# A change to a kernel

A Trainium2 kernel in Tile for eight cores. Each change is traced through the code before it is run; then its result is given, and at the end why.

## The inputs

From the reference program:

~~~python
kernel_name = 'mk_adaln_ffn_d1_seqx_r2_428bd9'
~~~

The reference program's inputs, by name, type and shape, before any split over the cores:

~~~text
x: bfloat16 [32, 128, 2048]
cond_128: bfloat16 [32, 128]
L0_cond_W0: bfloat16 [128, 128]
L0_cond_b0: bfloat16 [128]
L0_cond_W1: bfloat16 [128, 128]
L0_cond_b1: bfloat16 [128]
L0_cond_W2: bfloat16 [128, 8]
L0_cond_b2: bfloat16 [8]
L0_cond_weight: bfloat16 [8, 128, 128, 1]
L0_cond_bias_k: bfloat16 [8, 128]
L0_ffn_W_base: bfloat16 [2048, 2048]
L0_ffn_b_base: bfloat16 [2048]
L0_ffn_W_router: bfloat16 [8, 2048]
L0_ffn_b_router: bfloat16 [8]
L0_ffn_lora_A: bfloat16 [8, 2048, 16]
L0_ffn_lora_B: bfloat16 [8, 16, 2048]
~~~

## The kernel

This version passes the check below.

~~~python
import concourse.bass as bass
import concourse.tile as tile
from concourse import mybir
from concourse.libnrt import PhysicalAddress, logical_to_physical_core_id, get_dma_mask_from_physical
BF = mybir.dt.bfloat16
F32 = mybir.dt.float32
ALU = mybir.AluOpType
ACT = mybir.ActivationFunctionType
AX = mybir.AxisListType
ET = mybir.EngineType
RANKS = [list(range(8))]
S8 = ("core_a", "core_b", "hbm")
def input_shard_spec():
    return {
        "x": (S8, None, None),
        "cond_128": (S8, None),
        "L0_ffn_W_base": (None, S8),
        "L0_ffn_W_router": (None, S8),
        "L0_ffn_lora_A": (None, S8, None),
    }
def kernel(tc, ins, outs):
    nc = tc.nc
    out = outs[0]
    x = ins["x"]
    W = ins["L0_ffn_W_base"]
    NB, P, D = 4, 128, 2048
    NK = 16
    NL = 136
    DEP = mybir.DependencyInfo(mybir.DependencyClass.Sync, mybir.DependencyReason.DATA)
    from contextlib import ExitStack
    es = ExitStack()
    cst = es.enter_context(tc.sbuf_pool(name="cst", bufs=1))
    big = es.enter_context(tc.sbuf_pool(name="big", bufs=1))
    wrk = es.enter_context(tc.sbuf_pool(name="wrk", bufs=2))
    wrk1 = es.enter_context(tc.sbuf_pool(name="wrk1", bufs=1))
    pacc = es.enter_context(tc.psum_pool(name="pacc", bufs=4))
    py = es.enter_context(tc.psum_pool(name="py", bufs=2))
    pl = es.enter_context(tc.psum_pool(name="pl", bufs=1))
    ms = ExitStack()
    ms.enter_context(tc.manual_schedule())
    ident = cst.tile([P, P], BF, name="ident")
    zc = cst.tile([P, 1], F32, name="zc")
    nc.vector.memset(zc[:], 0.0)
    b2r = cst.tile([P, 8], BF, name="b2r")
    nc.vector.memset(b2r[:], 0.0)
    ones4 = cst.tile([P, NB], BF, name="ones4")
    nc.vector.memset(ones4[:], 1.0)
    one0 = cst.tile([P, P], BF, name="one0")
    nc.vector.memset(one0[:], 0.0)
    nc.vector.memset(one0[0:1, :], 1.0)
    condT = cst.tile([P, NB], BF, name="condT")
    w0 = cst.tile([P, P], BF, name="w0")
    b0 = cst.tile([P, 1], BF, name="b0")
    w1 = cst.tile([P, P], BF, name="w1")
    b1 = cst.tile([P, 1], BF, name="b1")
    w2 = cst.tile([P, 8], BF, name="w2")
    bks = cst.tile([P, P], BF, name="bks")
    br = cst.tile([P, 8], BF, name="br")
    wk = cst.tile([P, 8, P], BF, name="wk")
    wr = cst.tile([8, 256], BF, name="wr")
    lb = cst.tile([P, D], BF, name="lb")
    bb = cst.tile([P, D], BF, name="bb")
    wn_all = big.tile([P, 16, 256], BF, name="wn_all")
    wn = [wn_all[:, a0:a0 + n, :] for a0, n in ((0, 2), (2, 2), (4, 4), (8, 4), (12, 4))]
    xb = [big.tile([P, D], BF, name=f"x{b}") for b in range(NB)]
    WID = (256, 256 + NL, 512, 512, 512)
    OFF = (0, 256, 512, 1024, 1536)
    send_all = big.tile([P, 2 * sum(WID)], BF, name="send_all")
    send = [send_all[:, 2 * sum(WID[:i]):2 * sum(WID[:i + 1])].rearrange("p (k c) -> p k c", k=2) for i in range(5)]
    WT = [big.tile([P, NK, 256 if i == 1 else w], BF, name=f"WT{i}") for i, w in enumerate(WID)]
    WTr = big.tile([P, NK, NL], BF, name="WTr")
    send1 = send_all[:, 2 * WID[0]:2 * WID[0] + 2 * WID[1]]
    send[1] = send1[:, 0:512].rearrange("p (k c) -> p k c", k=2)
    sendr = send1[:, 512:].rearrange("p (k c) -> p k c", k=2)
    def load_wn(i):
        n = 128 * (2, 2, 4, 4, 4)[i]
        return nc.sync.dma_start(out=wn[i], in_=W[OFF[i]:OFF[i] + n, :].rearrange("(a p) d -> p a d", p=P))
    nc.gpsimd.dma_start(out=b1[:], in_=ins["L0_cond_b1"][:].rearrange("(p o) -> p o", o=1))
    nc.gpsimd.dma_start(out=w2[:], in_=ins["L0_cond_W2"][:, :])
    nc.gpsimd.dma_start(out=b2r[0:1, :], in_=ins["L0_cond_b2"][:].rearrange("(o k) -> o k", o=1))
    nc.sync.dma_start(out=condT[:], in_=ins["cond_128"][:, :].rearrange("b e -> e b"), allow_slow_non_contiguous=True)
    nc.sync.dma_start(out=w0[:], in_=ins["L0_cond_W0"][:, :])
    nc.sync.dma_start(out=b0[:], in_=ins["L0_cond_b0"][:].rearrange("(p o) -> p o", o=1))
    nc.sync.dma_start(out=w1[:], in_=ins["L0_cond_W1"][:, :])
    load_wn(0)
    nc.sync.dma_start(out=wk[:], in_=ins["L0_cond_weight"][:, :, :, :].rearrange("k o i u -> (k o i u)").rearrange("(p l i) -> p l i", p=P, l=8))
    bbr = cst.tile([P, D], BF, name="bbr")
    nc.vector.memset(bbr[:], 0.0)
    nc.sync.dma_start(out=bbr[0:1, :], in_=ins["L0_ffn_b_base"][:].rearrange("(o k) -> o k", o=1))
    nc.sync.dma_start(out=xb[0][:], in_=x[0, :, :])
    nc.sync.dma_start(
        out=bks[:],
        in_=ins["L0_cond_bias_k"][:, :].unsqueeze(1).to_broadcast([8, 16, P]),
    )
    load_wn(1)
    nc.sync.dma_start(out=wr[:], in_=ins["L0_ffn_W_router"][:, :])
    cc_stack = ExitStack()
    NSLOT = 5
    st = big.tile([P, NSLOT, 7, 512], BF, name="st")
    cc = cc_stack.enter_context(tc.collective(replica_groups=RANKS, shared_outs=[t[:] for t in WT] + [WTr[:], st[:]], sems=30))
    nc.gpsimd.memset(ident[:], 0.0)
    nc.gpsimd.affine_select(out=ident[:], in_=ident[:], compare_op=ALU.not_equal, fill=1.0, base=0, pattern=[[-1, P]], channel_multiplier=1)
    body(tc, nc, ins, out, locals())
    ms.close()
    es.close()
def body(tc, nc, ins, out, env):
    from types import SimpleNamespace
    e = SimpleNamespace(**env)
    NB, P, D, NK, NL = e.NB, e.P, e.D, e.NK, e.NL
    cst, big, wrk, pacc, py, pl = e.cst, e.big, e.wrk, e.pacc, e.py, e.pl
    ident, wn, send, WT, xb, WID, OFF = e.ident, e.wn, e.send, e.WT, e.xb, e.WID, e.OFF
    one0, zc = e.one0, e.zc
    gd = cst.tile([P, 1], F32, name="gd")
    nc.scalar.activation(gd[:], zc[:], ACT.Gelu)
    ones8 = cst.tile([P, 8], F32, name="ones8")
    nc.vector.memset(ones8[:], 1.0)
    invk = cst.tile([P, 8], F32, name="invk")
    for k in range(8):
        nc.vector.memset(invk[:, k:k + 1], 1.0 / (k + 1))
    def transpose_piece(i, evac):
        n = (2, 2, 4, 4, 4)[i]
        last = None
        pt = pacc.tile([P, 2, 512], BF, tag="acc", name="pt")
        for kk in range(2):
            for a in range(n):
                nc.tensor.transpose(pt[:, kk, a * P:(a + 1) * P], wn[i][:, a, kk * P:(kk + 1) * P], ident[:])
        dst = send[i][:, :, 0:n * P]
        if evac == "dve":
            last = nc.vector.tensor_copy(out=dst, in_=pt[:, :, 0:n * P])
        else:
            last = nc.scalar.copy(dst, pt[:, :, 0:n * P])
        return last
    cc_state = {}
    def held(dma, on):
        tc.add_manual_dep(dma.ins, on.ins.name, e.DEP, reason="keep the queue free for the gather")
    b0f = cst.tile([P, 1], F32, name="b0f")
    nc.vector.tensor_copy(out=b0f[:], in_=e.b0[:])
    b1f = cst.tile([P, 1], F32, name="b1f")
    nc.vector.tensor_copy(out=b1f[:], in_=e.b1[:])
    pwm = py.tile([P, P], F32, tag="py", name="pwm")
    def warm(n):
        for _ in range(n):
            nc.tensor.matmul(pwm[:], lhsT=one0[:], rhs=one0[:], start=True, stop=True)
    warm(18)
    p1 = pl.tile([P, NB], F32, tag="lr", name="p1")
    nc.tensor.matmul(p1[:], lhsT=e.w0[:], rhs=e.condT[:], start=True, stop=True)
    h1 = cst.tile([P, NB], BF, name="h1")
    nc.scalar.activation(h1[:], p1[:], ACT.Gelu, bias=b0f[:])
    warm(4)
    p2 = pl.tile([P, NB], F32, tag="rt", name="p2")
    nc.tensor.matmul(p2[:], lhsT=e.w1[:], rhs=h1[:], start=True, stop=True)
    h2 = cst.tile([P, NB], BF, name="h2")
    nc.scalar.activation(h2[:], p2[:], ACT.Gelu, bias=b1f[:])
    w2x = cst.tile([P, 8, 16], BF, name="w2x")
    nc.vector.tensor_copy(out=w2x[:], in_=e.w2[:].unsqueeze(2).to_broadcast([P, 8, 16]))
    b2x = cst.tile([P, 8, 16], BF, name="b2x")
    nc.vector.tensor_copy(out=b2x[:], in_=e.b2r[:].unsqueeze(2).to_broadcast([P, 8, 16]))
    p3 = pl.tile([P, NB, 9], F32, tag="lr", name="p3")
    for b in range(NB):
        nc.tensor.matmul(p3[:, b, 0:8], lhsT=h2[:, b:b + 1].to_broadcast([P, P]), rhs=e.w2[:], start=True, stop=False)
        nc.tensor.matmul(p3[:, b, 0:8], lhsT=one0[:], rhs=e.b2r[:], start=False, stop=True)
    nc.tensor.matmul(p3[:, :, 8], lhsT=w2x[:].rearrange("p k s -> p (k s)"), rhs=h2[:], start=True, stop=False)
    nc.tensor.matmul(p3[:, :, 8], lhsT=b2x[:].rearrange("p k s -> p (k s)"), rhs=e.ones4[:], start=False, stop=True)
    mx = cst.tile([P, NB], F32, name="mx")
    nc.vector.tensor_reduce(out=mx[:], in_=p3[:, :, 0:8], axis=AX.X, op=ALU.max)
    z = cst.tile([P, NB, 9], F32, name="z")
    nc.vector.tensor_tensor(out=z[:], in0=p3[:], in1=mx[:].unsqueeze(2).to_broadcast([P, NB, 9]), op=ALU.subtract)
    m16 = cst.tile([P, 16], F32, name="m16")
    nc.vector.tensor_reduce(out=m16[:], in_=ident[:].rearrange("p (k s) -> p s k", k=8), axis=AX.X, op=ALU.add)
    ev0 = transpose_piece(0, "dve")
    pbs = []
    for q in range(2):
        pbs.append((pacc, py)[q].tile([P, 512], F32, tag=("acc", "py")[q], name="pb"))
        nc.tensor.matmul(pbs[q][:], lhsT=one0[:], rhs=e.bbr[:, q * 512:(q + 1) * 512], start=True, stop=True)
    ex = cst.tile([P, NB, 9], F32, name="ex")
    nc.scalar.activation(ex[:], z[:], ACT.Exp)
    for q in range(2):
        nc.scalar.copy(e.bb[:, q * 512:(q + 1) * 512], pbs[q][:])
    am = cst.tile([P, NB, 16], BF, name="am")
    amop = nc.vector.tensor_tensor(
        out=am[:], in0=ex[:, :, 8:9].to_broadcast([P, NB, 16]),
        in1=m16[:].unsqueeze(1).to_broadcast([P, NB, 16]), op=ALU.mult,
    )
    ssum = cst.tile([P, NB], F32, name="ssum")
    nc.vector.tensor_reduce(out=ssum[:], in_=ex[:, :, 0:8], axis=AX.X, op=ALU.add)
    rs = cst.tile([P, NB], F32, name="rs")
    nc.vector.reciprocal(rs[:], ssum[:])
    pagg = pacc.tile([P, 8, NB, 16], F32, tag="acc", name="pagg")
    for l in range(8):
        nc.tensor.matmul(pagg[:, l, :, :].rearrange("p b s -> p (b s)"), lhsT=e.wk[:, l, :], rhs=am[:].rearrange("p b s -> p (b s)"), start=True, stop=True)
    pb2 = pl.tile([P, 512], F32, tag="rt", name="pb2")
    nc.tensor.matmul(pb2[:], lhsT=one0[:], rhs=e.bbr[:, 1024:1536], start=True, stop=True)
    pab = pacc.tile([P, NB, P], F32, tag="acc", name="pab")
    for b in range(NB):
        nc.tensor.matmul(pab[:, b, :], lhsT=am[:, b, 0:1].to_broadcast([P, P]), rhs=e.bks[:], start=True, stop=True)
    agg = [cst.tile([P, P], BF, name=f"agg{b}") for b in range(NB)]
    agop = []
    aggb = [cst.tile([P, P], BF, name=f"aggb{b}") for b in range(NB)]
    for b in range(NB):
        agop.append(nc.vector.tensor_scalar(
            out=agg[b][:].rearrange("p (s l) -> p s l", l=8), in0=pagg[:, :, b, :].rearrange("p l s -> p s l"),
            scalar1=rs[:, b:b + 1], scalar2=None, op0=ALU.mult,
        ))
        nc.scalar.activation(aggb[b][:], pab[:, b, :], ACT.Copy, scale=rs[:, b:b + 1])
    for h in range(2):
        x1dma = nc.sync.dma_start(out=xb[1][:, h * 1024:(h + 1) * 1024], in_=e.x[1, :, h * 1024:(h + 1) * 1024])
        held(x1dma, agop[0])
    nc.sync.dma_start(out=xb[2][:], in_=e.x[2, :, :])
    for kk in range(2):
        nc.sync.dma_start(
            out=e.sendr[:, kk, 0:128].rearrange("p (e r) -> p e r", e=8),
            in_=ins["L0_ffn_lora_A"][:, kk * P:(kk + 1) * P, :].rearrange("e p r -> p e r"),
        )
    yT = [big.tile([P, NK, P], BF, name=f"yT{b}") for b in range(NB)]
    def y_group(b, g, act=False, pool=None):
        pk = (pool or py).tile([P, 4, P], F32, tag=(("rt" if pool is pl else "acc") if pool else "py"), name="pk")
        for q in range(4):
            k = 4 * g + q
            if act:
                nc.tensor.matmul(pk[:, q, :], lhsT=one0[:], rhs=aggb[b][:], start=True, stop=False)
            nc.tensor.matmul(pk[:, q, :], lhsT=xb[b][:, k * P:(k + 1) * P], rhs=agg[b][:], start=not act, stop=True)
        dst = yT[b][:, 4 * g:4 * g + 4, :]
        if act:
            nc.scalar.copy(dst, pk[:])
        else:
            nc.vector.tensor_tensor(out=dst, in0=pk[:], in1=aggb[b][:].unsqueeze(1).to_broadcast([P, 4, P]), op=ALU.add)
    def ys(b, at):
        return {k: (lambda g=g: y_group(b, g)) for k, g in at.items()}
    def add_residual(b, c0, c1, acc):
        return nc.vector.tensor_tensor(out=xb[b][:, c0:c1], in0=acc, in1=xb[b][:, c0:c1], op=ALU.add)
    def add_bias(b):
        nc.gpsimd.tensor_tensor(out=xb[b][:], in0=xb[b][:], in1=e.bb[:], op=ALU.add)
    def main_first(b, at={}):
        acc = pacc.tile([P, 512], F32, tag="acc", name="acc")
        for k in range(NK):
            if k in at:
                at[k]()
            nc.tensor.matmul(acc[:, 0:256], lhsT=yT[b][:, k, :], rhs=WT[0][:, k, :], start=(k == 0), stop=(k == NK - 1))
        return acc
    cc = e.cc
    posted = {}
    HALF = 8
    def chip_of(arm):
        rank = arm.logical % 8
        phys = [logical_to_physical_core_id(arm.logical - rank + r) for r in range(8)]
        return rank, phys
    def send_to(phys, rank, to, dst, src, sem, local, arm):
        cross = (1 << 16) - 1
        for r in range(8):
            cross &= get_dma_mask_from_physical(phys[rank], phys[r])
        mask = get_dma_mask_from_physical(phys[rank], phys[to])
        if mask != cross:
            mask &= ~cross
        assert bin(mask).count("1") == HALF
        pa = PhysicalAddress.from_phys(phys[to])
        cc.remote_dma(dst, src, remote_sem=sem, pid=pa.pnc, routing_id=pa.rid, dma_engine_mask=mask, local_sem=local)
        if local is cc.sems[13]:
            posted[arm.logical] = posted.get(arm.logical, 0) + HALF
    LOCAL = nc.gpsimd.remote_dma_broadcast_local_sem_inc
    def spread(i, local, k0=0, k1=2):
        inc = cc.remote_dma_broadcast_einops(
            WT[i][:].rearrange("p (r k) c -> p r k c", r=8)[:, :, k0:k1, :].rearrange("p r k c -> p r (k c)"),
            send[i][:, k0:k1, :].rearrange("p k c -> p (k c)"),
            remote_sem=cc.sems[i], repeat="R p f -> S p R f", local_sem=local,
        )
        assert inc == 16
    def gather_router():
        inc = cc.remote_dma_broadcast_einops(
            e.WTr[:].rearrange("p (r k) c -> p r (k c)", r=8), e.sendr.rearrange("p k c -> p (k c)"),
            remote_sem=cc.sems[29], repeat="R p f -> S p R f", local_sem=cc.sems[15],
        )
        cc.wait_inc(cc.sems[29], inc, acquire=[e.WTr[:]])
    def gather_arm(arm, i, via, k0=0, k1=2):
        rank, phys = chip_of(arm)
        local = cc.sems[13]
        halfway = e.st[:, i - 3, 0, 0:256]
        if rank == 0:
            for q, f in enumerate(via):
                if k0 == 0:
                    c = (q % 2) * 256
                    send_to(phys, 0, f, halfway, send[i][:, q // 2, c:c + 256], cc.sems[8 + i], local, arm)
            return
        spread(i, local, k0, k1)
        posted[arm.logical] = posted.get(arm.logical, 0) + LOCAL
        if rank in via and k1 == 2:
            q = via.index(rank)
            c = (q % 2) * 256
            cc.wait_inc(cc.sems[8 + i], HALF, acquire=[halfway])
            for j in range(8):
                send_to(phys, rank, (rank + j) % 8, WT[i][:, q // 2, c:c + 256], halfway, cc.sems[i], local, arm)
    def gathered(i, via=(), parts=1):
        cc.wait_inc(cc.sems[i], (7 * 2 * parts + len(via) * HALF) if via else 16, acquire=[WT[i][:]])
    def gather(i):
        spread(i, cc.sems[14 + i])
        gathered(i)
    whT = cst.tile([P, NB, P], BF, name="whT")
    def sparsemax(b, plr):
        zz = wrk.tile([P, 8], F32, name="zz")
        nc.vector.tensor_tensor(out=zz[:], in0=plr[:, 128:136], in1=e.br[:], op=ALU.add)
        so = wrk.tile([P, 8], F32, name="so")
        nc.vector.max(so[:], zz[:])
        cs = wrk.tile([P, 8], F32, name="cs")
        nc.vector.tensor_tensor_scan(cs[:], ones8[:], so[:], -1.0, ALU.mult, ALU.add)
        nc.vector.tensor_tensor(out=cs[:], in0=cs[:], in1=invk[:], op=ALU.mult)
        tau = wrk.tile([P, 1], F32, name="tau")
        nc.vector.tensor_reduce(out=tau[:], in_=cs[:], axis=AX.X, op=ALU.max)
        nc.vector.tensor_scalar(out=zz[:], in0=zz[:], scalar1=tau[:], scalar2=0.0, op0=ALU.subtract, op1=ALU.max)
        wh = wrk.tile([P, 8, 16], BF, name="wh")
        nc.vector.tensor_tensor(
            out=wh[:], in0=plr[:, 0:128].rearrange("p (e r) -> p e r", e=8),
            in1=zz[:].unsqueeze(2).to_broadcast([P, 8, 16]), op=ALU.mult,
        )
        return wh
    def wht(b, wh):
        pw = py.tile([P, P], BF, tag="py", name="pw")
        nc.tensor.transpose(pw[:], wh[:].rearrange("p e r -> p (e r)"), ident[:])
        nc.scalar.copy(whT[:, b, :], pw[:])
    def finish_first(b, acc):
        nc.tensor.matmul(acc[:, 256:512], lhsT=whT[:, b, :], rhs=e.lb[:, 256:512], start=False, stop=True)
        nc.tensor.matmul(acc[:, 0:256], lhsT=whT[:, b, :], rhs=e.lb[:, 0:256], start=True, stop=True)
        add_residual(b, 0, 512, acc[:])
    def finish_low(b):
        pf = py.tile([P, 256], F32, tag="py", name="pf")
        nc.tensor.matmul(pf[:], lhsT=whT[:, b, :], rhs=e.lb[:, 0:256], start=True, stop=True)
        add_residual(b, 0, 256, pf[:])
    def sent(i):
        cc.wait_inc(
            cc.sems[14 + i], nc.gpsimd.remote_dma_broadcast_local_sem_inc * (2 if i == 1 else 1),
            acquire_for_writing=[send[i]] + ([e.sendr] if i == 1 else []), block_collective=True,
        )
    HK = NK // 2
    tx = big.tile([P, HK, 512], BF, name="tx")
    tA = [
        WT[0][:].rearrange("p k c -> p (k c)").rearrange("p (k c) -> p k c", k=HK),
        tx[:],
        WT[3][:, 0:HK, :],
        e.wn_all[:].rearrange("p a c -> p (a c)").rearrange("p (k c) -> p k c", k=HK),
    ]
    quarters = WT[2][:].rearrange("p k c -> p (k c)").rearrange("p (q k c) -> p q k c", q=4, k=HK)
    tB = [quarters[:, q] for q in range(4)]
    lbd = {"A": e.bbr[:, 0:512], "B": e.bbr[:, 512:768]}
    def sub(dst, a, b):
        nc.vector.tensor_tensor(out=dst, in0=a, in1=b, op=ALU.subtract)
    class Cols:
        def __init__(self, o0, w, n0, n1, t, name):
            self.o0, self.w, self.t = o0, w, t
            self.b11, self.b21 = n0[:, 0:HK, :], n0[:, HK:NK, :]
            self.b12, self.b22 = n1[:, 0:HK, :], n1[:, HK:NK, :]
            self.lbd = lbd[name]
        def combine(self, i):
            t = self.t
            if i == 0:
                sub(t[0], self.b12, self.b11)
            elif i == 1:
                sub(t[1], self.b22, t[0])
            elif i == 2:
                sub(t[2], self.b22, self.b12)
            else:
                sub(t[3], self.b21, t[1])
        def combine_lora(self):
            sub(self.lbd, e.lb[:, self.o0:self.o0 + self.w], e.lb[:, self.o0 + self.w:self.o0 + 2 * self.w])
    class Rows:
        def __init__(self, ba, bc):
            self.ba, self.bc = ba, bc
            self.a11, self.a12 = yT[ba][:, 0:HK, :], yT[ba][:, HK:NK, :]
            self.a21, self.a22 = yT[bc][:, 0:HK, :], yT[bc][:, HK:NK, :]
            s1, s2, s4 = [big.tile([P, HK, P], BF, name=f"s{i}{ba}") for i in (1, 2, 4)]
            self.s = [s1[:], s2[:], self.a21, s4[:]]
        def combine(self, *which):
            s = self.s
            for i in which:
                if i == 0:
                    nc.vector.tensor_tensor(out=s[0], in0=self.a21, in1=self.a22, op=ALU.add)
                else:
                    sub(s[i], *((s[0], self.a11), (self.a11, self.a21), (self.a12, s[1]))[i - 1])
    class Super:
        def __init__(self, rows, cols, name):
            self.r, self.c, self.w = rows, cols, cols.w
            self.tag = name
            self.bank = {}
            self.hooks = {}
            self.ahead = False
        def prod(self, i, lhs, rhs, lora=None):
            w = self.w
            acc = pacc.tile([P, 512], F32, tag="acc", name="acc")
            self.bank[i] = acc[:, 0:w]
            for k in range(HK):
                for f in self.hooks.pop((i, k), ()):
                    f()
                nc.tensor.matmul(acc[:, 0:w], lhsT=lhs[:, k, :], rhs=rhs[:, k, :], start=(k == 0), stop=(lora is None and k == HK - 1))
            if lora is not None:
                nc.tensor.matmul(acc[:, 0:w], lhsT=whT[:, lora[0], :], rhs=lora[1], start=False, stop=True)
        def tmp(self, name):
            if name == "u":
                return wrk.tile([P, self.w], F32, name="u" + self.tag)[:]
            t = (e.wrk1 if name in ("t12", "t22") else wrk).tile([P, 512], F32, name=name)
            return t[:, 0:self.w]
        def cut(self, row, col):
            o0 = self.c.o0 + col * self.w
            return ((self.r.ba, self.r.bc)[row], o0, o0 + self.w)
        def xs(self, row, col):
            b, o0, o1 = self.cut(row, col)
            return xb[b][:, o0:o1]
        def lb(self, col):
            o0 = self.c.o0 + col * self.w
            return e.lb[:, o0:o0 + self.w]
        def add(self, dst, a, b):
            nc.vector.tensor_tensor(out=dst, in0=a, in1=b, op=ALU.add)
        def p1(self):
            self.prod(1, self.r.a11, self.c.b11)
            self.u = self.tmp("u")
            nc.scalar.copy(self.u, self.bank[1])
            self.t11 = self.tmp("t11")
            self.add(self.t11, self.u, self.xs(0, 0))
        def p2(self):
            self.prod(2, self.r.a12, self.c.b21, (self.r.ba, self.lb(0)))
            self.add(self.xs(0, 0), self.bank[2], self.t11)
        def p6(self):
            self.prod(6, self.r.s[1], self.c.t[1])
            self.add(self.u, self.bank[6], self.u)
            self.add(self.xs(0, 1) if self.ahead else self.t12, self.t12, self.u)
        def p5(self):
            self.prod(5, self.r.s[0], self.c.t[0])
            if self.ahead:
                self.add(self.t12, self.bank[5], self.t12)
            else:
                self.t12 = self.tmp("t12")
                self.add(self.t12, self.bank[5], self.xs(0, 1))
            self.t22 = self.tmp("t22")
            self.add(self.t22, self.bank[5], self.xs(1, 1))
        def p7(self):
            self.prod(7, self.r.s[2], self.c.t[2], (self.r.bc, self.lb(1)))
            self.add(self.u, self.bank[7], self.u)
            self.add(self.xs(1, 1), self.t22, self.u)
            self.add(self.u, self.u, self.xs(1, 0))
        def p4(self):
            self.prod(4, self.r.a22, self.c.t[3], (self.r.bc, self.c.lbd))
            self.add(self.xs(1, 0), self.bank[4], self.u)
        def p3_first(self):
            self.ahead = True
            self.prod(3, self.r.s[3], self.c.b22, (self.r.ba, self.lb(1)))
            self.t12 = self.tmp("t12")
            self.add(self.t12, self.bank[3], self.xs(0, 1))
        def p3(self):
            self.prod(3, self.r.s[3], self.c.b22, (self.r.ba, self.lb(1)))
            self.add(self.xs(0, 1), self.bank[3], self.t12)
    accs = {}
    whs = {}
    def main_second(b, tag, at={}, wide=True, after=False):
        acc = pacc.tile([P, 512], F32, tag="acc", name="acc") if wide else None
        plr = pl.tile([P, NL], F32, tag=tag, name="plr")
        def wide_step(k):
            nc.tensor.matmul(acc[:, 256:512], lhsT=yT[b][:, k, :], rhs=WT[1][:, k, :], start=(k == 0), stop=False)
        def router_step(k):
            nc.tensor.matmul(plr[:], lhsT=yT[b][:, k, :], rhs=e.WTr[:, k, :], start=(k == 0), stop=(k == NK - 1))
        for k in range(2 * NK if after else NK):
            if k in at:
                at[k]()
            if wide and k < NK:
                wide_step(k)
            if not after:
                router_step(k)
            elif k >= NK:
                router_step(k - NK)
        accs[b] = acc
        whs[b] = sparsemax(b, plr)
    def main_last(b):
        acc = pacc.tile([P, 512], F32, tag="acc", name="acc")
        for k in range(NK):
            nc.tensor.matmul(acc[:, 0:256], lhsT=yT[b][:, k, :], rhs=WT[1][:, k, 0:256], start=(k == 0), stop=False)
        nc.tensor.matmul(acc[:, 0:256], lhsT=whT[:, b, :], rhs=e.lb[:, 256:512], start=False, stop=True)
        add_residual(b, 256, 512, acc[:, 0:256])
    def first(b, at={}):
        acc = main_first(b, at)
        return add_residual(b, 0, 256, acc[:, 0:256])
    def lora_steps(b, k0, k1):
        return {k0: lambda: wht(b, whs[b]), k1: lambda: finish_first(b, accs[b]) if accs[b] is not None else finish_low(b)}
    def plan_of(cuts):
        plan = []
        unit = at = 0
        for cut in cuts:
            w = cut[2] - cut[1]
            if at + w > 512:
                unit, at = unit + 1, 0
            plan.append((*cut, unit, at, at + w))
            at += w
            if at == 512:
                unit, at = unit + 1, 0
        return plan
    VIA = ((1, 2, 4, 5), (3, 6, 7, 1))
    def exchange(plan, i0, i1, local, between={}):
        st = e.st
        seen = {}
        arrive = []
        for _, _, _, u, s0, _ in plan:
            at = (u % e.NSLOT, sum(1 for v, c in seen if v == u and c < s0))
            seen[(u, s0)] = at
            arrive.append(at)
        order = sorted(set(arrive))
        arrive = [cc.sems[19 + order.index(at)] for at in arrive]
        credit = [cc.sems[5 + v % e.NSLOT] for v in range(plan[-1][3] + 1)]
        units = plan[-1][3] + 1
        closes = {c[3]: i for i, c in enumerate(plan)}
        for arm in tc.SwitchCoreId([ET.Pool, ET.SP], n=128):
            rank = arm.logical % 8
            base = arm.logical - rank
            phys0 = logical_to_physical_core_id(base)
            p0 = PhysicalAddress.from_phys(phys0)
            peers = [logical_to_physical_core_id(base + r) for r in range(1, 8)]
            bits = [bin(get_dma_mask_from_physical(ph, phys0)).count("1") for ph in peers]
            sent = posted.get(arm.logical, 0)
            def give(v):
                for r in range(1, 8):
                    pa = PhysicalAddress.from_phys(peers[r - 1])
                    mask = get_dma_mask_from_physical(phys0, peers[r - 1])
                    cc.remote_sem_update(
                        credit[v], pid=pa.pnc, routing_id=pa.rid, dma_engine_mask=mask & -mask,
                        release=[st[:, v % e.NSLOT, r - 1, :]], local_sem=local,
                    )
                return 7
            for i, (b, o0, o1, u, s0, s1) in enumerate(plan):
                if not i0 <= i < i1:
                    continue
                slot = u % e.NSLOT
                if rank == 0:
                    nc.sync.dma_start(out=out[b, :, o0:o1], in_=xb[b][:, o0:o1])
                    cc.wait_inc(arrive[i], sum(bits), acquire=[st[:, slot, :, s0:s1]])
                    nc.sync.dma_start(
                        out=out[:, :, o0:o1].rearrange("(r b) t o -> b t r o", b=NB)[b, :, 1:8, :],
                        in_=st[:, slot, :, s0:s1],
                    )
                    if i1 == len(plan):
                        for v in (range(u + 1) if i == i0 else [u]):
                            if i >= closes[v] and v + e.NSLOT < units:
                                sent += give(v)
                else:
                    if s0 == 0 and u >= e.NSLOT:
                        cc.wait_inc(credit[u - e.NSLOT], 1, block_collective=True)
                    cc.remote_dma(
                        st[:, slot, rank - 1, s0:s1], xb[b][:, o0:o1], remote_sem=arrive[i],
                        pid=p0.pnc, routing_id=p0.rid,
                        dma_engine_mask=get_dma_mask_from_physical(peers[rank - 1], phys0),
                        local_sem=local,
                    )
                    sent += bits[rank - 1]
                if i in between:
                    piece, kk = between[i]
                    posted[arm.logical] = sent
                    gather_arm(arm, piece, VIA[piece - 3], kk, kk + 1)
                    sent = posted[arm.logical]
            if i1 < len(plan):
                posted[arm.logical] = sent
            if i1 == len(plan):
                cc.wait_inc(local, sent, block_collective=True)
    gather(0)
    nc.gpsimd.dma_start(out=e.br[:], in_=ins["L0_ffn_b_router"][:].rearrange("(o k) -> o k", o=1).to_broadcast([P, 8]))
    y_group(0, 0)
    y_group(0, 1)
    y_group(0, 2, False, pacc)
    y_group(0, 3, False, pacc)
    nc.scalar.copy(e.bb[:, 1024:1536], pb2[:])
    ev1 = transpose_piece(1, "act")
    def router_columns():
        pwr = pl.tile([P, 2, 8], BF, tag="rt", name="pwr")
        for kk in range(2):
            nc.tensor.transpose(pwr[:, kk, :], e.wr[:, kk * P:(kk + 1) * P], ident[0:8, 0:8])
        nc.scalar.copy(e.sendr[:, :, 128:136], pwr[:])
    acc0 = main_first(0, ys(1, {14: 0, 15: 1}))
    router_columns()
    pb = pacc.tile([P, 512], F32, tag="acc", name="pb")
    nc.tensor.matmul(pb[:], lhsT=one0[:], rhs=e.bbr[:, 1536:2048], start=True, stop=True)
    nc.scalar.copy(e.bb[:, 1536:2048], pb[:])
    y_group(1, 2)
    y_group(1, 3, False, pacc)
    r0 = add_residual(0, 0, 256, acc0[:, 0:256])
    held(e.load_wn(2), r0)
    nc.sync.dma_start(out=xb[3][:], in_=e.x[3, :, :])
    e.load_wn(3)
    nc.sync.dma_start(out=e.lb[:], in_=ins["L0_ffn_lora_B"][:, :, :].rearrange("e r o -> (e r) o"))
    gather(1)
    gather_router()
    add_bias(0)
    first(1, {**ys(2, {10: 0, 13: 1})})
    add_bias(1)
    first(2, ys(2, {0: 2, 4: 3}))
    r01, r23 = Rows(0, 1), Rows(2, 3)
    cA = Cols(512, 512, WT[2][:], WT[3][:], tA, "A")
    cB = Cols(1536, 256, WT[4][:, :, 0:256], WT[4][:, :, 256:512], tB, "B")
    A01, A23, B01, B23 = Super(r01, cA, "A"), Super(r23, cA, "A"), Super(r01, cB, "B"), Super(r23, cB, "B")
    tail = ((1, 1), (1, 0), (0, 1))
    plan = plan_of(
        [(1, 0, 512), (3, 0, 512), (0, 0, 256), (2, 0, 256)]
        + [t.cut(0, 0) for t in (A01, A23)]
        + [A01.cut(*rc) for rc in ((0, 1), (1, 1), (1, 0))] + [A23.cut(*rc) for rc in tail]
        + [t.cut(*rc) for t in (B01, B23) for rc in ((0, 0), *tail)]
        + [(0, 256, 512), (2, 256, 512)]
    )
    ev2 = []
    main_second(1, "lr", {12: lambda: ev2.append(transpose_piece(2, "act")), **ys(3, {24: 0, 27: 1, 31: 3}), 30: lambda: y_group(3, 2, False, pl)}, after=True)
    held(e.load_wn(4), ev2[0])
    gather(2)
    transpose_piece(3, "act")
    for arm in tc.SwitchCoreId([ET.Pool], n=128):
        gather_arm(arm, 3, VIA[0], 0, 1)
    add_bias(2)
    first(3)
    main_second(0, "rt", lora_steps(1, 4, 12), wide=False)
    exchange(plan, 0, 1, cc.sems[13], {0: (3, 1)})
    gathered(3, VIA[0], 2)
    add_bias(3)
    r01.combine(0, 1, 3)
    r23.combine(0)
    main_second(3, "lr", lora_steps(0, 11, 14))
    transpose_piece(4, "act")
    main_second(2, "rt", wide=False)
    A01.hooks = {(1, k): [f] for k, f in lora_steps(3, 5, 7).items()}
    A01.p1()
    r01.combine(2)
    r23.combine(1, 3)
    cA.combine_lora()
    cB.combine_lora()
    cA.combine(0)
    A23.hooks = {(1, k): [f] for k, f in lora_steps(2, 3, 5).items()}
    A23.p1()
    exchange(plan, 1, 4, cc.sems[13], {2: (4, 0), 3: (4, 1)})
    gathered(4, VIA[1], 2)
    A01.p2()
    cA.combine(1)
    A23.p2()
    cA.combine(2)
    cA.combine(3)
    A01.p3_first()
    A01.p5()
    A01.p6()
    A01.p7()
    A01.p4()
    r23.combine(2)
    A23.p5()
    A23.p6()
    A23.p7()
    cB.combine(0)
    A23.p4()
    cB.combine(1)
    A23.p3()
    cB.combine(2)
    cB.combine(3)
    for t in (B01, B23):
        t.p1()
        t.p2()
        t.p5()
        t.p6()
        t.p7()
        t.p4()
        t.p3()
    main_last(0)
    main_last(2)
    for i in range(3):
        sent(i)
    exchange(plan, 4, len(plan), cc.sems[13])
    e.cc_stack.close()
~~~

## The check

Each version is built for the chip and then run in the instruction-level simulator with its race detector on. The run must end, and the outputs must be finite and agree with the reference within bounds. A version can fail by a data race, a semaphore race, a deadlock, NaN or inf, wrong values, a read of memory that it has not written, or a refusal by the build. The simulator fills memory that was never written with NaN and refuses most reads of bytes that still belong to an earlier tile. Tile gives a tile its slot at its first write; tiles of one tag take their slots in the order in which the code first writes them, while other ready work may be reordered; a deadlock over slots is found when the kernel is built.

## Change 1, to the kernel above

~~~diff
--- before.py
+++ after.py
@@ -529,8 +529,8 @@
                         out=out[:, :, o0:o1].rearrange("(r b) t o -> b t r o", b=NB)[b, :, 1:8, :],
                         in_=st[:, slot, :, s0:s1],
                     )
-                    if i1 == len(plan):
-                        for v in (range(u + 1) if i == i0 else [u]):
+                    if i >= 4:
+                        for v in (range(u + 1) if i == 4 else [u]):
                             if i >= closes[v] and v + e.NSLOT < units:
                                 sent += give(v)
                 else:
@@ -613,20 +613,22 @@
     main_second(3, "lr", lora_steps(0, 11, 14))
     transpose_piece(4, "act")
     main_second(2, "rt", wide=False)
-    A01.hooks = {(1, k): [f] for k, f in lora_steps(3, 5, 7).items()}
+    lora3 = lora_steps(3, 7, 1)
+    A01.hooks = {(1, 7): [lora3[7]]}
     A01.p1()
     r01.combine(2)
     r23.combine(1, 3)
     cA.combine_lora()
     cB.combine_lora()
     cA.combine(0)
-    A23.hooks = {(1, k): [f] for k, f in lora_steps(2, 3, 5).items()}
+    A23.hooks = {(1, 1): [lora3[1]], **{(1, k): [f] for k, f in lora_steps(2, 3, 5).items()}}
     A23.p1()
-    exchange(plan, 1, 4, cc.sems[13], {2: (4, 0), 3: (4, 1)})
-    gathered(4, VIA[1], 2)
+    exchange(plan, 1, 4, cc.sems[13])
     A01.p2()
     cA.combine(1)
     A23.p2()
+    exchange(plan, 4, 6, cc.sems[13], {4: (4, 0), 5: (4, 1)})
+    gathered(4, VIA[1], 2)
     cA.combine(2)
     cA.combine(3)
     A01.p3_first()
@@ -656,5 +658,5 @@
     main_last(2)
     for i in range(3):
         sent(i)
-    exchange(plan, 4, len(plan), cc.sems[13])
+    exchange(plan, 6, len(plan), cc.sems[13])
     e.cc_stack.close()
~~~

### Trace

1. Hunks in order.
 (a) In `exchange`, the guard `if i1 == len(plan)` becomes `if i >= 4`, and `i == i0` becomes `i == 4`. It touches credit semaphores 5..9, local semaphore 13 and `st`.
 (b) `lora3 = lora_steps(3, 7, 1)`. `A01.hooks` keeps only the entry at k=7. `A23.hooks` gains (1,1). It touches pacc "acc", py "py", `whT[:, 3]` and `xb[3][:, 0:512]`.
 (c) `exchange(plan, 1, 4, ...)` loses its `between`. A new `exchange(plan, 4, 6, ..., {4: (4, 0), 5: (4, 1)})` and `gathered(4, ...)` come after `A23.p2()`. The gather moved there touches `WT[4]`, `send[4]`, `st` slot 1 and semaphores 4, 12 and 13.
 (d) The last exchange starts at 6.

2. Plan indices by hand.
 Entries 0 and 1 are units 0 and 1. Entries 2 and 3 share unit 2. Entry 4 is (0,512,1024), unit 3, and entry 5 is (2,512,1024), unit 4.
 Entries 6..11 are units 5..10. Entries 12..19 pair up into units 11..14, and 20 and 21 are unit 15. That is 22 entries and 16 units.
 `closes` is 0:0, 1:1, 2:3, 3:4, 4:5, 5:6 and so on.

3. Hunk (a): is any credit lost or given twice across the split?
 - Old, last call with i0=4: at i=4, `range(4)` gave v=0..3; at i=5, v=4; at i=6, v=5.
 - New, call (4,6): at i=4, u=3, so `range(4)` gives v=0..3, since closes are 0,1,3,4 and v+5<16. At i=5 it gives v=4.
 - New, call (6,22): at i=6 the test `i == 4` is false, so `[5]` gives v=5. The last give is v=10 at i=11; at i=13, v=11 fails 11+5<16.
 - Calls (0,1) and (1,4) have i below 4 and give nothing.
 Each of v=0..10 is given once. Units 5..15 wait for `credit[u - 5]`, v=0..10, so the sets match.

4. Can two credits on one semaphore merge?
 `credit[0]` and `credit[5]` are both semaphore 5. Rank 0 gives v=5 at i=6, after `cc.wait_inc(arrive[6], ...)`. Each peer sends entry 6 only after `cc.wait_inc(credit[0], 1, ...)`. The second increment therefore follows the first wait on that peer.
 Sending v=0..4 earlier adds no second increment before that wait. Semaphores 5..9 are apart from 11, 12 (halfway), 13, 14..16 and 19..29.

5. May a peer overwrite `st` on rank 0 too early?
 `give` carries `release=[st[:, v % e.NSLOT, r - 1, :]]`, and it follows the `out` DMAs that read the slot: entries 0..3 in earlier calls, entry 4 just above. The internals of `release` are not printed, but its operand covers the whole slot row of that rank, and the reading DMA is traced before it.

6. Does the local count survive the split?
 `sent = posted.get(...)` starts it. `sent += give(v)` adds 7. Around the gather, `posted[arm.logical] = sent` precedes `gather_arm`, and `sent = posted[...]` follows. At the end `if i1 < len(plan): posted[arm.logical] = sent` holds for i1=6.
 The last call starts from that value, and only it waits for `sent`. The gives of call (4,6) are inside the total.

7. Hunk (b), names.
 `lora_steps(3, 7, 1)` is `{7: wht, 1: finish}`, so both `lora3[7]` and `lora3[1]` exist. `accs[3]` is a tile because `main_second(3, "lr", ...)` is wide, so the second calls `finish_first(3, accs[3])`.
 For A23 the keys are (1,1), (1,3) and (1,5), all distinct. `accs[2]` is None, so (1,5) runs `finish_low(2)`. HK is 8, so k=7 is reached in `A01.p1`.

8. Does the longer life of `accs[3]` jam the four "acc" slots?
 First-write order is: `first(3)` acc, `accs[3]`, pt of `transpose_piece(4)`, A01 bank 1, A23 bank 1, A01 bank 2. `router_step` and `wht` use other pools.
 A23 bank 1 is written at k=0, before the hook at k=1. It needs a fourth live slot beside `accs[3]`, pt and A01 bank 1. That slot is the one of `accs[1]`, released by its `add_residual(1, 0, 512, ...)` in `main_second(0)`, long traced.
 A01 bank 2 then needs one of the four slots free, and pt's is freed by its ScalarE copy. The last reader of `accs[3]` is `add_residual(3, 0, 512, ...)` on VectorE, traced in `A23.p1` before `A01.p2`. In front of that add VectorE has t11, `r01.combine(2)`, `r23.combine(1, 3)`, the lora subtractions and `cA.combine(0)`. None of them needs bank 2, so there is no cycle.

9. Accumulation in the held bank.
 Columns 256:512 opened with start at k=0 of `main_second(3)`. `finish_first` adds there with start=False, then writes 0:256 with start=True. The Trainium skill states that a first_mm matmul clears written bits over the whole bank and leaves the data, so 256:512, already complete, keeps its sums.
 Among what runs between now are `A01.p1` and the first matmul of `A23.p1`, in other slots. Two live tiles hold different banks, so their start flags do not touch these bits.

10. Who writes `whT[:, 3, :]` before its reads?
 `wht(3, whs[3])` at k=7 of `A01.p1` transposes into `pw` and copies by ScalarE. The first reader is `finish_first` at A23 k=1, then `A23.p7`.
 `wh` has two buffers: whs[3] and whs[2] are both live and no third is made. On the "py" tag come pw(3), pw(2) and pf(2), with pw(3) drained by its ScalarE copy before pf is needed.

11. Is `xb[3][:, 0:512]` final before it is sent?
 Entry 1, (3,0,512), is in `exchange(plan, 1, 4, ...)`, traced after `A23.p1()`, where the residual is added. Entry 3 reads `xb[2][:, 0:256]`, written by `finish_low(2)` at k=5 of the same product. Both writers precede the call.

12. Entries 4 and 5 in the new place.
 `A01.p2` writes `self.xs(0, 0)`, which is `xb[0][:, 512:1024]`. `A23.p2` writes `xb[2][:, 512:1024]`. Both stand above the new exchange. Later writes to rows 0 and 2 are to 1024 and up, and 256:512 by `main_last`.

13. Can the gather inside call (4,6) hang?
 Peer: sends entry 4 (u=3, no credit), spreads half 0, sends entry 5, spreads half 1. A via rank then waits for semaphore 12 to rise by 8.
 Rank 0: waits for entry 4 from all peers, gives credits, sends four halfway pieces (k0 is 0), then waits for entry 5. Peers send entry 4 before any wait, and entry 5 before the halfway wait.
 `gathered(4, VIA[1], 2)` then counts 7*2*2+4*8 = 60, from 14 spreads of 2 and 4 vias of 8. All are posted inside this call on every rank, so it can be met.

14. Does anything read `WT[4]` earlier, or reuse `send[4]` or the halfway bytes?
 The first reads of `WT[4]` are `cB.combine(0)` after `A23.p7`, then the other `cB.combine` calls and `B01.p1`, all below `gathered(4, ...)`. `cB.combine_lora` reads only `e.lb`.
 `tA[3]` overlays `wn_all`, whose last readers are the transposes of piece 4, and not `send_all`. `halfway` is `st[:, 1, 0, 0:256]` on ranks 3, 6, 7 and 1, which receive no plan entries; rank 0 does not write its own copy. `cA.combine(2)` writes `WT[3]`, gathered long before.

15. Weighing.
 No fault was found. Moving a gather and splitting the credits keeps every count. The riskiest new access is the longer hold of `accs[3]` across A01 bank 1 and A23 bank 1; four buffers cover it, and `add_residual(b, 0, 512, acc[:])` frees it before `A01.p2`. The remaining doubt lies in unprinted collective bookkeeping for credits sent in an earlier core switch. The forecast is a pass.

Verdict before the run: it passes the check (chance of passing: 83 in 100).

### Result

The version passed the check.

## Why change 1 passed

A near version deadlocked:

~~~text
concourse.bass_interp.DeadlockException: Deadlock detected!
 Core 5 deadlocked waiting for Sem106 (collective_5_88), sem=0 is_ge 1 in instruction I-16682
 Core 5 deadlocked waiting for Sem106 (collective_5_88), sem=0 is_ge 3 in instruction I-17995
 Core 1 deadl
~~~

From that version to this one:

~~~diff
--- before.py
+++ after.py
@@ -530,6 +530,6 @@
                         in_=st[:, slot, :, s0:s1],
                     )
-                    if i1 == len(plan):
-                        for v in (range(u + 1) if i == i0 else [u]):
+                    if i >= 4:
+                        for v in (range(u + 1) if i == 4 else [u]):
                             if i >= closes[v] and v + e.NSLOT < units:
                                 sent += give(v)
~~~

The place most easily broken is when the credit for unit 0 is given. Entry 6 is unit 5, which reuses slot 0. Each peer holds at `cc.wait_inc(credit[u - e.NSLOT], 1, block_collective=True)` until rank 0 gives `credit[0]`. The lines that keep this right are `if i >= 4:` and `range(u + 1) if i == 4`: v=0..3 are given at entry 4 and v=4 at entry 5, before entry 6 is traced.

In the near version the call for entries 4 and 5 gives nothing, because `i1 == len(plan)` is false. The first credits come in the last call, at i = i0 = 6. There the give for v=0 follows the `out` DMA that reads slot 0 for entry 6, and its `release=[st[:, v % e.NSLOT, r - 1, :]]` covers those same bytes. So the credit waits for that read, the read for entry 6 to arrive, and entry 6 for the credit.

The message fits: Core 5 waits on `collective_5_88` at 0, for 1 and for 3. Units 5, 10 and 15 wait on `cc.sems[5]` for 1, 2 and 3. Among the credit semaphores only `cc.sems[5]` is announced up to 3 (v=0, 5 and 10); `cc.sems[6]` to `cc.sems[9]` stop at 2, so the counts agree with the 5 in the name. The wait for 1 is unit 5's, which `block_collective=True` makes a wait held on Pool. Pool cannot get past it to unit 15's wait, so the wait for 3 fits the one at the end of the kernel, where every announced count is waited for. The rule that a release follows earlier accesses to its bytes rests on the code's `release=` and this message.

On a chip. No chip run of this version is shown, and a pass in the simulator leaves that open.

The trace in hindsight. The forecast was right. Step 3 decided it by showing v=0..3 given at i=4 and v=4 at i=5. Steps 3 to 5 hold the parts of the near version's cycle, but never ask what happens if v=0 is given only at entry 6.

Step 13 is false in "Rank 0: waits for entry 4 from all peers", "then waits for entry 5" and "A via rank then waits": none of these `wait_inc` calls has `block_collective=True`, so each only declares a count and holds no engine. Later uses of the acquired `st` bytes wait, such as the `out` DMA and the forwarding sends. Its count of 28 + 32 = 60 is right.

Step 4's order rests on `wait_inc(arrive[6], ...)`, which holds nothing. The order comes through the slot 0 read and `release`.

Step 5 left the internals of `release` open; step 15's doubt about credits in an earlier switch is settled for the simulator.

To carry over. When a credit-controlled exchange is split into several calls, check that each slot's credit is issued before the entry that reuses that slot is read: a release traced after that read waits for the very send it should permit.
